# A change to a kernel

A Trainium2 kernel in Tile for eight cores. Each change is traced through the code before it is run; then its result is given, and at the end why.

## The inputs

From the reference program:

~~~python
kernel_name = 'mk_seq_postln_d1_jaxref_r8_811099'
~~~

The reference program's inputs, by name, type and shape, before any split over the cores:

~~~text
L0_attn_x: bfloat16 [8, 512, 128]
L0_attn_proj_mat: bfloat16 [8, 128]
L0_attn_Wq: bfloat16 [128, 128]
L0_attn_bq: bfloat16 [128]
L0_attn_Wk: bfloat16 [128, 128]
L0_attn_bk: bfloat16 [128]
L0_attn_Wv: bfloat16 [128, 128]
L0_attn_bv: bfloat16 [128]
L0_attn_Wo: bfloat16 [128, 128]
L0_attn_bo: bfloat16 [128]
L0_ffn_W1: bfloat16 [8, 128, 512]
L0_ffn_b1: bfloat16 [8, 512]
L0_ffn_W2: bfloat16 [8, 512, 128]
L0_ffn_b2: bfloat16 [8, 128]
L0_ffn_Wr: bfloat16 [128, 8]
L0_ffn_br: bfloat16 [8]
~~~

## The kernel

This version passes the check below.

~~~python
import contextlib
import math
import concourse.bass as bass
import concourse.tile as tile
from concourse import mybir
F32 = mybir.dt.float32
F16 = mybir.dt.float16
BF16 = mybir.dt.bfloat16
I16 = mybir.dt.int16
ALU = mybir.AluOpType
ACTF = mybir.ActivationFunctionType
ENG = mybir.EngineType
MAGIC = 12582912.0
TURN = 65536.0
P_SCALE = 4096.0
Q_SCALE = TURN / (2.0 * math.pi * math.sqrt(8.0)) / P_SCALE
EPS = 1e-5
ORDER = """
sh00:A sh01:A sq00:D ss00:A sq01:G ss01:A ps02:P wm00:P sh02:A ps03:P wm01:P sh03:A sq02:D ss02:A sq03:D ss03:A ps12:P wm02:P
sh12:A ps10:P po0:P sh10:A sq12:D wm03:P ss12:A sq10:D ss10:A oT0:D ps11:P py0:P wm12:P sh11:A bn0:D ps13:P ag0:D wm10:P ss11:A
sq11:D ad0:G pw0:G sh13:A wm11:P ps23:P ss13:A lg0:D sq13:G m80:D x10:D sh23:A mk0:D ps21:P nb0:D pT0:P wm13:P th0:A sq23:D x1T0:A
po1:P sh21:A r0:D ss23:A rB00:P sq21:D rB01:P ss21:A oT1:D ps22:P xr00:D py1:P prT0:P sh22:A ps32:P xr01:D w100:P rT0:A w102:P
ss22:A sq22:G re00:D res0:P w105:P re02:A ps20:P bn1:D w200:P re05:A ag1:D w107:P ad1:G w101:P sh20:A pw1:G re07:D w205:P re01:A
w104:P sq20:G w202:P lg1:D re04:D ss20:A w103:P w106:P sh32:A w207:P m81:D x11:D w201:P re03:A nb1:D po2:P sq32:G mk1:D re06:D
th1:A ss32:A w203:P r1:D oT2:D w206:P w204:P py2:P pT1:P b20:D rB10:P bn2:D x1T1:A rB11:P a20:D ag2:D ps30:P xr10:D d20:G ad2:G
ps31:P p20:G sh30:A prT1:P xr11:D w111:P pw2:G rT1:A w113:P ss30:A re11:D w116:P sq30:G re13:A ps33:P y0:D w112:P re16:A lg2:D
w114:P m82:D x12:D res1:P sh33:A w213:P re14:D w216:P re12:A w115:P sq33:G mk2:D pT2:P nb2:D w214:P sh31:A re15:D w117:P x1T2:A
w110:P th2:A re17:D w212:P sq31:G ss31:A w215:P w211:P re10:A r2:D rB20:P ss33:A rB21:P xr20:D w210:P w217:P po3:P xr21:D b21:D
w123:P oT3:D w126:P a21:D re23:A w124:P d21:G re26:D py3:P p21:G prT2:P re24:A w125:P bn3:D rT2:A w120:P y1:D re25:A w121:P ag3:D
re20:D res2:P ad3:G w224:P re21:A pw3:G w122:P w225:P re22:D w127:P w221:P re27:A w226:P lg3:D m83:D w223:P x13:D w220:P nb3:D
mk3:D pT3:P w222:P th3:A x1T3:D w227:P r3:D rB31:P b22:D prT3:P rB30:P a22:D xr31:D rT3:A d22:G p22:G xr30:D w136:P w134:P re36:A
y2:D w130:P re34:D res3:P re30:A w131:P w236:P re31:D w132:P w137:P re32:A w234:P re37:D w135:P w231:P re35:A w133:P w237:P re33:D
w230:P w232:P w235:P w233:P b23:D a23:D d23:G p23:G y3:D
"""
def input_shard_spec():
    return {"L0_attn_x": (("core_a", "core_b", "hbm"), None, None)}
def kernel(tc, ins, outs):
    nc = tc.nc
    out = outs[0]
    I = {k.split("_", 1)[1]: v for k, v in ins.items()}
    groups = [list(range(8))]
    es = contextlib.ExitStack()
    with es:
        cp = es.enter_context(tc.sbuf_pool(name="const", bufs=1))
        fp = es.enter_context(tc.sbuf_pool(name="feat", bufs=3))
        wp = es.enter_context(tc.sbuf_pool(name="work", bufs=2))
        hp = es.enter_context(tc.sbuf_pool(name="hid", bufs=8))
        pf = es.enter_context(tc.psum_pool(name="pf", bufs=2))
        kpools = contextlib.ExitStack()
        pk = kpools.enter_context(tc.psum_pool(name="pk", bufs=2))
        psm = kpools.enter_context(tc.psum_pool(name="pks", bufs=1))
        x_sb = cp.tile([128, 4, 128], BF16, name="x_sb")
        nc.sync.dma_start(out=x_sb[:], in_=I["attn_x"][0].rearrange("(p t) d -> p t d", t=4))
        w_sb = cp.tile([128, 4, 128], BF16, name="w_sb")
        nc.scalar.dma_start(out=w_sb[:, 0, :], in_=I["attn_Wk"][:, :])
        prep = cp.tile([64, 128], BF16, name="prep")
        nc.sync.dma_start(out=prep[:], in_=I["attn_proj_mat"][:, :].unsqueeze(0).broadcast_to([8, 8, 128]))
        nc.scalar.preload_act_table_set("silu_and_others")
        ident = cp.tile([128, 128], BF16, name="ident")
        nc.gpsimd.memset(ident[:], 1.0)
        nc.gpsimd.affine_select(out=ident[:], in_=ident[:], pattern=[[-1, 128]], compare_op=ALU.is_equal, fill=0.0, base=0, channel_multiplier=1)
        rows = cp.tile([1, 4, 128], BF16, name="rows")
        nc.gpsimd.dma_start(out=rows[:, 0, :], in_=I["attn_bk"][:].unsqueeze(0))
        mask = cp.tile([64, 8], F32, name="mask")
        nc.gpsimd.memset(mask[:], P_SCALE)
        nc.gpsimd.affine_select(out=mask[:], in_=mask[:], pattern=[[-8, 8]], compare_op=ALU.is_ge, fill=0.0, base=0, channel_multiplier=1)
        nc.gpsimd.affine_select(out=mask[:], in_=mask[:], pattern=[[8, 8]], compare_op=ALU.is_ge, fill=0.0, base=7, channel_multiplier=-1)
        nc.sync.dma_start(out=w_sb[:, 1, :], in_=I["attn_Wv"][:, :])
        for i, n in ((1, "attn_bq"), (3, "attn_bo"), (2, "attn_bv")):
            nc.sync.dma_start(out=rows[:, i, :], in_=I[n][:].unsqueeze(0))
        for i, n in ((2, "attn_Wq"), (3, "attn_Wo")):
            nc.sync.dma_start(out=w_sb[:, i, :], in_=I[n][:, :])
        w1 = cp.tile([128, 8, 512], BF16, name="w1")
        w1r = cp.tile([127, 8, 512], BF16, name="w1r")
        w2 = cp.tile([128, 8, 4, 128], BF16, name="w2")
        b2 = cp.tile([8, 128], BF16, name="b2")
        wr = cp.tile([128, 8], BF16, name="wr")
        nc.sync.dma_start(out=wr[:], in_=I["ffn_Wr"][:, :])
        brb = cp.tile([128, 8], BF16, name="brb")
        nc.sync.dma_start(out=brb[:], in_=I["ffn_br"][:].unsqueeze(0).broadcast_to([128, 8]))
        nc.sync.dma_start(out=w1[0:127], in_=I["ffn_W1"][:, 0:127, :].rearrange("e d h -> d e h"))
        nc.sync.dma_start(out=w1r[:], in_=I["ffn_W1"][:, 127, :].unsqueeze(0).broadcast_to([127, 8, 512]))
        nc.sync.dma_start(out=w1[127:128], in_=I["ffn_b1"][:, :].unsqueeze(0))
        nc.sync.dma_start(out=w2[:], in_=I["ffn_W2"][:, :, :].rearrange("e (p c) d -> p e c d", c=4))
        nc.sync.dma_start(out=b2[:], in_=I["ffn_b2"][:, :])
        kT = cp.tile([128, 2, 512], F16, name="kT")
        qT = cp.tile([128, 2, 512], F16, name="qT")
        bdp = cp.tile([128, 8, 128], BF16, name="bdp")
        ones = cp.tile([1, 128], BF16, name="ones")
        wsrc = cp.tile([128, 256], BF16, name="wsrc")
        nc.vector.memset(wsrc[:], 1.0)
        nc.vector.memset(bdp[64:128], MAGIC / 64)
        nc.vector.memset(ones[:], 1.0)
        nc.vector.memset(kT[64:128], 1.0)
        nc.gpsimd.memset(qT[64:128], 1.0)
        mhalf = cp.tile([128, 128], F16, name="mhalf")
        nc.gpsimd.memset(mhalf[:], -0.5)
        pw = cp.tile([128, 1], F32, name="pw")
        nc.gpsimd.memset(pw[:], -0.5)
        x1t = cp.tile([128, 4, 128], F16, name="x1t")
        nc.gpsimd.memset(x1t[:], 1.0)
        kvpad = cp.tile([128, 2, 4, 4, 32], F16, name="kvpad")
        nc.gpsimd.memset(kvpad[:].rearrange("p a b c d -> p (a b c d)"), 0.0)
        cen = cp.tile([128, 128], BF16, name="cen")
        nc.gpsimd.tensor_scalar(out=cen[:], in0=ident[:], scalar1=-1.0 / 128, scalar2=None, op0=ALU.add)
        xin = cp.tile([128, 136], F16, name="xin")
        nc.gpsimd.tensor_copy(out=xin[:, 0:128], in_=ident[:])
        ident16 = xin[:, 0:128]
        woT = cp.tile([128, 136], F16, name="woT")
        xb = cp.tile([128, 4, 128], F16, name="xb")
        xT = cp.tile([128, 4, 128], BF16, name="xT")
        wT = cp.tile([128, 4, 128], BF16, name="wT")
        xTf = xT[:].rearrange("p t q -> p (t q)")
        v_sb = cp.tile([128, 4, 128], F16, name="v_sb")
        sin_s = 2.0 * math.pi / TURN
        half_s = math.pi / TURN
        def sines(ps, n, s_out, u_out, sq):
            w = ps[:].bitcast(I16).rearrange("p (n two) -> p n two", two=2)[:, :, 0]
            hs = wp.tile([128, 1024], F16, name="hs", tag="hs", bufs=4)
            nc.scalar.activation(hs[:, 0:n], w, ACTF.Sin, scale=half_s)
            nc.scalar.activation(s_out, w, ACTF.Sin, scale=sin_s)
            sq.tensor_tensor(out=u_out, in0=hs[:, 0:n], in1=hs[:, 0:n], op=ALU.mult)
        def new_feat():
            return fp.tile([128, 2048], F16, name="fs", tag="fs"), fp.tile([128, 2048], F16, name="fu", tag="fu")
        def project_first(a):
            ps = pk.tile([64, 128], F32, name="pj", tag="kf")
            nc.tensor.matmul(ps[:], wT[:, 0, 64 * a : 64 * a + 64], xTf[:, 0:128], start=True, stop=False)
            nc.tensor.matmul(ps[:], rows[:, 0, 64 * a : 64 * a + 64], ones[:], start=False, stop=True)
            if a == 0:
                nc.scalar.activation(kT[0:64, a, 0:128], ps[:], ACTF.Copy, scale=Q_SCALE)
            else:
                nc.vector.tensor_scalar(out=kT[0:64, a, 0:128], in0=ps[:], scalar1=Q_SCALE, scalar2=None, op0=ALU.mult)
        def project(tgt, wi, bi, a, lo):
            ps = pf.tile([64, 512], F32, name="pj", tag="f")
            nc.tensor.matmul(ps[:, lo:512], wT[:, wi, 64 * a : 64 * a + 64], xTf[:, lo:512], start=True, stop=True)
            nc.vector.tensor_scalar(out=tgt[0:64, a, lo:512], in0=ps[:, lo:512], scalar1=Q_SCALE, scalar2=bias[:, 2 * bi + a : 2 * bi + a + 1], op0=ALU.mult, op1=ALU.add)
        with tc.manual_schedule(engines={ENG.PE, ENG.Activation, ENG.DVE}):
            hot = psm.tile([128, 256], F32, name="hot", tag="misc")
            def heat(n):
                for _ in range(n):
                    nc.tensor.matmul(hot[:], wsrc[:, 0:128], wsrc[:], start=True, stop=True)
            heat(9)
            ptt = psm.tile([128, 8, 128], BF16, name="ptt", tag="kv")
            pt, pt2 = ptt[:, 0:4, :], ptt[:, 4:8, :]
            for t in range(4):
                nc.tensor.transpose(pt[:, t, :], x_sb[:, t, :], ident[:])
            nc.tensor.transpose(pt2[:, 0, :], w_sb[:, 0, :], ident[:])
            heat(2)
            nc.vector.tensor_copy(out=xT[:, 0:1, :], in_=pt[:, 0:1, :])
            nc.scalar.copy(out=wT[:, 0, :], in_=pt2[:, 0, :])
            for j in range(8):
                if j % 3 != 2:
                    nc.vector.tensor_scalar(out=bdp[0:64, j, :], in0=prep[:], scalar1=mask[:, j : j + 1], scalar2=None, op0=ALU.mult)
                else:
                    nc.scalar.activation(bdp[0:64, j, :], prep[:], ACTF.Copy, scale=mask[:, j : j + 1])
            project_first(0)
            project_first(1)
            heat(3)
            nc.vector.tensor_copy(out=xT[:, 1:4, :], in_=pt[:, 1:4, :])
            KF = [new_feat() for _ in range(3)]
            KF.append(None)
            def kmm(ps, t, a, hh):
                nc.tensor.matmul(ps, kT[:, a, 128 * t : 128 * t + 128], bdp[:, 4 * hh : 4 * hh + 4, :], start=True, stop=True)
            def kunit(u):
                ps = pk.tile([128, 1024], F32, name="ps", tag="kf")
                for hh in range(2):
                    kmm(ps[:, 512 * hh : 512 * hh + 512], u // 2, u % 2, hh)
                return ps
            def ksines(u, ps):
                if u // 2 == 3 and u % 2 == 0:
                    KF[3] = new_feat()
                sl = slice(1024 * (u % 2), 1024 * (u % 2) + 1024)
                sines(ps, 1024, KF[u // 2][0][:, sl], KF[u // 2][1][:, sl], nc.vector)
            u0 = []
            for hh in range(2):
                ps = pf.tile([128, 512], F32, name="psf", tag="f")
                kmm(ps[:], 0, 0, hh)
                u0.append(ps)
            KP = {1: kunit(1)}
            for hh in range(2):
                sl = slice(512 * hh, 512 * hh + 512)
                sines(u0[hh], 512, KF[0][0][:, sl], KF[0][1][:, sl], nc.vector)
            pj = pk.tile([128, 1024], F32, name="pj", tag="kf")
            for i in range(2):
                for a in range(2):
                    nc.tensor.matmul(pj[0:64, 2 * i + a : 2 * i + a + 1], rows[:, i, 64 * a : 64 * a + 64], ones[:, 0:1], start=True, stop=True)
            nc.tensor.matmul(pj[:, 4:5], rows[:, 3, :], ones[:, 0:1], start=True, stop=True)
            for a in range(2):
                nc.tensor.matmul(pj[0:64, 512 * a + 128 : 512 * a + 512], wT[:, 0, 64 * a : 64 * a + 64], xTf[:, 128:512], start=True, stop=True)
            bias = cp.tile([64, 4], F32, name="bias")
            nc.vector.tensor_scalar(out=bias[:], in0=pj[0:64, 0:4], scalar1=Q_SCALE, scalar2=None, op0=ALU.mult)
            bocol = cp.tile([128, 1], F32, name="bocol")
            nc.vector.tensor_copy(out=bocol[:], in_=pj[:, 4:5])
            for a in range(2):
                nc.vector.tensor_scalar(out=kT[0:64, a, 128:512], in0=pj[0:64, 512 * a + 128 : 512 * a + 512], scalar1=Q_SCALE, scalar2=bias[:, a : a + 1], op0=ALU.mult, op1=ALU.add)
            for i in (1, 2, 3):
                nc.tensor.transpose(pt2[:, i, :], w_sb[:, i, :], ident[:])
            nc.vector.tensor_copy(out=wT[:, 1:3, :], in_=pt2[:, 1:3, :])
            nc.vector.tensor_copy(out=woT[:, 0:128], in_=pt2[:, 3, :])
            heat(4)
            KP[2] = kunit(2)
            ksines(1, KP[1])
            pv = pf.tile([128, 4, 128], F32, name="pv", tag="f")
            for t in range(4):
                nc.tensor.matmul(pv[:, t, :], xT[:, t, :], wT[:, 1, :], start=True, stop=False, skip_group_check=True)
                nc.tensor.matmul(pv[:, t, :], ones[:], rows[:, 2, :], start=False, stop=True, skip_group_check=True)
            nc.vector.tensor_copy(out=v_sb[:], in_=pv[:])
            KP[3] = kunit(3)
            ksines(2, KP[2])
            heat(4)
            KP[4] = kunit(4)
            kv = psm.tile([128, 2, 128], F32, name="kv", tag="kv")
            def kvmm(u):
                t, a = u // 2, u % 2
                if a == 0:
                    nc.tensor.matmul(kv[:, 0, :], mhalf[:], v_sb[:, t, :], start=(t == 0), stop=False, skip_group_check=True)
                for h in range(8 * a, 8 * a + 8):
                    for c, f in ((0, KF[t][1]), (1, KF[t][0])):
                        nc.tensor.matmul(kv[:, c, 8 * h : 8 * h + 8], f[:, 128 * h : 128 * h + 128], v_sb[:, t, 8 * h : 8 * h + 8],
                                         start=False, stop=(u == 7 or u == 6), skip_group_check=True)
            def router_fold():
                pw3 = pf.tile([128, 8], F32, name="pw3", tag="f")
                nc.tensor.matmul(pw3[:], cen[:], wr[:], start=True, stop=True)
                nc.vector.tensor_copy(out=xin[:, 128:136], in_=pw3[:])
            def router_fold2():
                pw4 = pf.tile([128, 8], F32, name="pw4", tag="f")
                nc.tensor.matmul(pw4[:], w_sb[:, 3, :], xin[:, 128:136], start=True, stop=True)
                nc.vector.tensor_copy(out=woT[:, 128:136], in_=pw4[:])
            def qmm(t, q):
                ps = pf.tile([128, 512], F32, name="psf", tag="f")
                for j in range(4):
                    nc.tensor.matmul(ps[:, 128 * j : 128 * j + 128], bdp[:, 4 * (q % 2) + j, :], qT[:, q // 2, 128 * t : 128 * t + 128], start=True, stop=True)
                return ps
            P = {}
            for u in range(8):
                if 2 <= u <= 6:
                    ksines(u + 1, KP[u + 1])
                if u == 6:
                    for q in range(2):
                        P[0, q] = qmm(0, q)
                heat(4 if u > 0 else 2)
                kvmm(u)
                if 1 <= u <= 3:
                    KP[u + 4] = kunit(u + 4)
                if u in (1, 2):
                    project(qT, 2, 1, u - 1, 0)
                if u == 2:
                    router_fold()
                    nc.vector.tensor_scalar(out=xb[:].rearrange("p t q -> p (t q)"), in0=xTf, scalar1=bocol[:], scalar2=None, op0=ALU.add)
                if u == 3:
                    router_fold2()
                if 3 <= u <= 6:
                    e = 2 * (u - 3)
                    nc.vector.tensor_tensor(out=w1[0:127, e : e + 2], in0=w1[0:127, e : e + 2], in1=w1r[:, e : e + 2], op=ALU.subtract)
            kvc = cp.tile([128, 128], F16, name="kvc")
            for c, sc in ((0, 4.0 / 128), (1, 1.0 / 128)):
                dst = bass.AP(tensor=kvpad[:].tensor, offset=kvpad[:, c, 0, 0, 0:8].offset, ap=[kvpad[:].ap[0], [128, 4], [40, 4], [1, 8]])
                nc.vector.tensor_scalar(out=dst, in0=kv[:, c, :].rearrange("p (g j d) -> p g j d", g=4, j=4), scalar1=sc, scalar2=None, op0=ALU.mult)
            nc.vector.tensor_scalar(out=kvc[:], in0=kv[:, 0, :], scalar1=4.0 / 128, scalar2=None, op0=ALU.mult)
        kpools.close()
        pz_pool = es.enter_context(tc.psum_pool(name="pz", bufs=3))
        patt = es.enter_context(tc.psum_pool(name="patt", bufs=2))
        pacc = es.enter_context(tc.psum_pool(name="pacc", bufs=1))
        T = {}
        OPS = {}
        def op(f):
            OPS[f.__name__] = f
            return f
        def fkey(t):
            if ("fs", t) not in T:
                T["fs", t], T["fu", t] = new_feat()
            return T["fs", t], T["fu", t]
        def phase(t, q):
            w = T["ps", t, q][:].bitcast(I16).rearrange("p (n two) -> p n two", two=2)[:, :, 0]
            return w, slice(512 * q, 512 * q + 512)
        @op
        def ps(e, t, q):
            T["ps", t, q] = qmm(t, q)
        @op
        def sh(e, t, q):
            T["hs", t, q] = wp.tile([128, 512], F16, name="hs5", tag="hs5", bufs=5)
            nc.scalar.activation(T["hs", t, q][:], phase(t, q)[0], ACTF.Sin, scale=half_s)
        @op
        def ss(e, t, q):
            w, sl = phase(t, q)
            nc.scalar.activation(fkey(t)[0][:, sl], w, ACTF.Sin, scale=sin_s)
        @op
        def sq(e, t, q):
            e.tensor_tensor(out=fkey(t)[1][:, 512 * q : 512 * q + 512], in0=T["hs", t, q][:], in1=T["hs", t, q][:], op=ALU.mult)
        @op
        def wm(e, t, q):
            pw_ = pz_pool.tile([128, 512], F32, name="warmq", tag="pz")
            nc.tensor.matmul(pw_[:], mhalf[:], fkey(t)[0][:, 512 * q : 512 * q + 512], start=True, stop=True)
        def copy(e, out, in_):
            if e is nc.scalar:
                e.copy(out=out, in_=in_)
            else:
                e.tensor_copy(out=out, in_=in_)
        @op
        def po(e, t):
            fs, fu = fkey(t)
            p = T["po", t] = patt.tile([128, 128], F32, name="po", tag="att")
            for j in range(4):
                for c, f in ((0, fu), (1, fs)):
                    for g in range(4):
                        h = 4 * g + j
                        nc.tensor.matmul(p[32 * g : 32 * g + 32, :], kvpad[:, c, g, j, :], f[:, 128 * h : 128 * h + 128],
                                         start=(j == 0 and c == 0), stop=False, skip_group_check=True)
            for g in range(4):
                nc.tensor.matmul(p[32 * g : 32 * g + 32, :], kvc[:, 32 * g : 32 * g + 32], mhalf[:], start=False, stop=True, skip_group_check=True)
        @op
        def oT(e, t):
            T["oT", t] = wp.tile([128, 128], F16, name="oT")
            copy(e, T["oT", t][:], T["po", t][:])
        @op
        def py(e, t):
            p = T["py", t] = patt.tile([128, 136], F32, name="py", tag="att")
            nc.tensor.matmul(p[:], xb[:, t, :], xin[:], start=True, stop=False)
            nc.tensor.matmul(p[:], T["oT", t][:], woT[:], start=False, stop=True)
        def bn_(t, k, src):
            T["st", t, k] = wp.tile([128, 6], F32, name="st")
            nc.vector.bn_stats(out=T["st", t, k][:], in_=src)
        def ag_(t, k):
            T["mv", t, k] = wp.tile([128, 2], F32, name="mv", bufs=4)
            nc.vector.bn_aggr(out=T["mv", t, k][:], in_=T["st", t, k][:])
        def ad_(t, k):
            T["rs", t, k] = wp.tile([128, 1], F32, name="rs", bufs=4)
            nc.gpsimd.tensor_scalar(out=T["rs", t, k][:], in0=T["mv", t, k][:, 1:2], scalar1=EPS, scalar2=None, op0=ALU.add)
        def pw_(t, k):
            nc.gpsimd.tensor_tensor(out=T["rs", t, k][:], in0=T["rs", t, k][:], in1=pw[:], op=ALU.pow)
        def norm(t, k, dst, src):
            nc.vector.tensor_scalar(out=dst, in0=src, scalar1=T["mv", t, k][:, 0:1], scalar2=T["rs", t, k][:], op0=ALU.subtract, op1=ALU.mult)
        OPS["bn"] = lambda e, t: bn_(t, 0, T["py", t][:, 0:128])
        OPS["ag"] = lambda e, t: ag_(t, 0)
        OPS["ad"] = lambda e, t: ad_(t, 0)
        OPS["pw"] = lambda e, t: pw_(t, 0)
        OPS["b2"] = lambda e, t: bn_(t, 1, T["acc", t][:])
        OPS["a2"] = lambda e, t: ag_(t, 1)
        OPS["d2"] = lambda e, t: ad_(t, 1)
        OPS["p2"] = lambda e, t: pw_(t, 1)
        @op
        def lg(e, t):
            T["lg", t] = wp.tile([128, 8], F32, name="lg")
            nc.vector.scalar_tensor_tensor(out=T["lg", t][:], in0=T["py", t][:, 128:136], scalar=T["rs", t, 0][:], in1=brb[:], op0=ALU.mult, op1=ALU.add)
        @op
        def x1(e, t):
            T["x1", t] = wp.tile([128, 128], F16, name="x1", bufs=3)
            norm(t, 0, T["x1", t][:], T["py", t][:, 0:128])
        @op
        def pT(e, t):
            T["pT", t] = patt.tile([128, 128], F16, name="pT", tag="att")
            nc.tensor.transpose(T["pT", t][:], T["x1", t][:], ident16)
        @op
        def x1T(e, t):
            copy(e, x1t[0:127, t, :], T["pT", t][0:127, :])
        @op
        def m8(e, t):
            T["m8", t] = wp.tile([128, 8], F32, name="m8")
            nc.vector.max(out=T["m8", t][:], in_=T["lg", t][:])
        @op
        def nb(e, t):
            T["nb", t] = wp.tile([128, 1], F32, name="nb")
            m = T["m8", t]
            nc.vector.tensor_scalar(out=T["nb", t][:], in0=m[:, 0:1], scalar1=m[:, 1:2], scalar2=-0.5, op0=ALU.add, op1=ALU.mult)
        @op
        def mk(e, t):
            T["mk", t] = wp.tile([128, 8], F32, name="mk")
            nc.vector.tensor_scalar(out=T["mk", t][:], in0=T["lg", t][:], scalar1=T["m8", t][:, 1:2], scalar2=0.5, op0=ALU.is_ge, op1=ALU.mult)
        @op
        def th(e, t):
            T["th", t] = wp.tile([128, 8], F32, name="th")
            nc.scalar.activation(T["th", t][:], T["lg", t][:], ACTF.Tanh, bias=T["nb", t][:])
        @op
        def r(e, t):
            T["r", t] = wp.tile([128, 8], F16, name="r")
            nc.vector.scalar_tensor_tensor(out=T["r", t][:], in0=T["th", t][:], scalar=1.0, in1=T["mk", t][:], op0=ALU.add, op1=ALU.mult)
        @op
        def rB(e, t, h):
            p = T["rB", t, h] = pz_pool.tile([128, 4, 128], F32, name="rB", tag="pz")
            for k in range(4):
                i = 4 * h + k
                nc.tensor.matmul(p[:, k, :], T["r", t][:, i : i + 1].broadcast_to([128, 128]), ident16, start=True, stop=True)
        @op
        def xr(e, t, h):
            if ("xr", t) not in T:
                T["xr", t] = wp.tile([128, 8, 128], F16, name="xr")
            nc.vector.tensor_tensor(out=T["xr", t][:, 4 * h : 4 * h + 4, :], in0=T["rB", t, h][:],
                                    in1=x1t[:, t, :].unsqueeze(1).broadcast_to([128, 4, 128]), op=ALU.mult)
        @op
        def prT(e, t):
            T["prT", t] = patt.tile([8, 128], F16, name="prT", tag="att")
            nc.tensor.transpose(T["prT", t][:], T["r", t][:], ident16)
        @op
        def rT(e, t):
            T["rT", t] = wp.tile([8, 128], F16, name="rT")
            copy(e, T["rT", t][:], T["prT", t][:])
        @op
        def res(e, t):
            T["acc", t] = pacc.tile([128, 128], F32, name="acc", tag="acc")
            T["left", t] = 8
            nc.tensor.matmul(T["acc", t][:], ident16, T["x1", t][:], start=True, stop=False, skip_group_check=True)
            nc.tensor.matmul(T["acc", t][:], T["rT", t][:], b2[:], start=False, stop=False, skip_group_check=True)
        @op
        def w1_(e, t, i):
            p = T["pz", t, i] = pz_pool.tile([128, 512], F32, name="pz", tag="pz")
            for c in range(4):
                lw = w1[:, i, :].rearrange("p (h c) -> p c h", c=4)[:, c, :]
                nc.tensor.matmul(p[:, 128 * c : 128 * c + 128], lw, T["xr", t][:, i, :], start=True, stop=True)
        @op
        def re(e, t, i):
            ht = T["ht", t, i] = hp.tile([128, 512], BF16, name="ht", tag="ht")
            if e is nc.scalar:
                e.activation(ht[:], T["pz", t, i][:], ACTF.Relu)
            else:
                e.tensor_scalar(out=ht[:], in0=T["pz", t, i][:], scalar1=0.0, scalar2=None, op0=ALU.max)
        @op
        def w2_(e, t, i):
            T["left", t] -= 1
            for c in range(4):
                nc.tensor.matmul(T["acc", t][:], T["ht", t, i][:, 128 * c : 128 * c + 128], w2[:, i, c, :], start=False,
                                 stop=(c == 3 and T["left", t] == 0), skip_group_check=True)
        OPS["w1"], OPS["w2"] = OPS["w1_"], OPS["w2_"]
        @op
        def y(e, t):
            yt = wp.tile([128, 128], BF16, name="y")
            norm(t, 1, yt[:], T["acc", t][:])
            every = T["every", t]
            inc = cc.remote_dma_broadcast_einops(every[:], yt[:], remote_sem=cc.sems[t], repeat="R p f -> S p R f")
            cc.wait_inc(cc.sems[t], inc, acquire=[every[:]])
            nc.sync.dma_start(out=out[:, :, :].rearrange("r (p t) d -> p t r d", t=4)[:, t], in_=every[:])
        T["ps", 0, 0], T["ps", 0, 1] = P[0, 0], P[0, 1]
        engine = {"P": nc.tensor, "A": nc.scalar, "D": nc.vector, "G": nc.gpsimd}
        for t in range(4):
            T["every", t] = cp.tile([128, 8, 128], BF16, name=f"every{t}")
        cc = es.enter_context(tc.collective(replica_groups=groups, shared_outs=[T["every", t][:] for t in range(4)], sems=4))
        with tc.manual_schedule(engines={ENG.PE, ENG.Activation, ENG.DVE, ENG.Pool}):
            for word in ORDER.split():
                name, e = word.split(":")
                base = next(k for k in sorted(OPS, key=len, reverse=True) if name.startswith(k) and name[len(k) :].isdigit())
                OPS[base](engine[e], *[int(c) for c in name[len(base) :]])
~~~

## The check

Each version is built for the chip and then run in the instruction-level simulator with its race detector on. The run must end, and the outputs must be finite and agree with the reference within bounds. A version can fail by a data race, a semaphore race, a deadlock, NaN or inf, wrong values, a read of memory that it has not written, or a refusal by the build. The simulator fills memory that was never written with NaN and refuses most reads of bytes that still belong to an earlier tile. Tile gives a tile its slot at its first write; tiles of one tag take their slots in the order in which the code first writes them, while other ready work may be reordered; a deadlock over slots is found when the kernel is built.

## Change 1, to the kernel above

~~~diff
--- before.py
+++ after.py
@@ -16,7 +16,7 @@
 Q_SCALE = TURN / (2.0 * math.pi * math.sqrt(8.0)) / P_SCALE
 EPS = 1e-5
 ORDER = """
-sh00:A sh01:A sq00:D ss00:A sq01:G ss01:A ps02:P wm00:P sh02:A ps03:P wm01:P sh03:A sq02:D ss02:A sq03:D ss03:A ps12:P wm02:P
+sh00:A sh01:A sq00:D ss00:A sq01:G ss01:A ps02:P km7:P kv0:D kv1:D wm00:P sh02:A ps03:P wm01:P sh03:A sq02:D ss02:A sq03:D ss03:A ps12:P wm02:P
 sh12:A ps10:P po0:P sh10:A sq12:D wm03:P ss12:A sq10:D ss10:A oT0:D ps11:P py0:P wm12:P sh11:A bn0:D ps13:P ag0:D wm10:P ss11:A
 sq11:D ad0:G pw0:G sh13:A wm11:P ps23:P ss13:A lg0:D sq13:G m80:D x10:D sh23:A mk0:D ps21:P nb0:D pT0:P wm13:P th0:A sq23:D x1T0:A
 po1:P sh21:A r0:D ss23:A rB00:P sq21:D rB01:P ss21:A oT1:D ps22:P xr00:D py1:P prT0:P sh22:A ps32:P xr01:D w100:P rT0:A w102:P
@@ -46,9 +46,9 @@
         wp = es.enter_context(tc.sbuf_pool(name="work", bufs=2))
         hp = es.enter_context(tc.sbuf_pool(name="hid", bufs=8))
         pf = es.enter_context(tc.psum_pool(name="pf", bufs=2))
+        patt = es.enter_context(tc.psum_pool(name="patt", bufs=1))
         kpools = contextlib.ExitStack()
         pk = kpools.enter_context(tc.psum_pool(name="pk", bufs=2))
-        psm = kpools.enter_context(tc.psum_pool(name="pks", bufs=1))
         x_sb = cp.tile([128, 4, 128], BF16, name="x_sb")
         nc.sync.dma_start(out=x_sb[:], in_=I["attn_x"][0].rearrange("(p t) d -> p t d", t=4))
         w_sb = cp.tile([128, 4, 128], BF16, name="w_sb")
@@ -122,41 +122,45 @@
             sq.tensor_tensor(out=u_out, in0=hs[:, 0:n], in1=hs[:, 0:n], op=ALU.mult)
         def new_feat():
             return fp.tile([128, 2048], F16, name="fs", tag="fs"), fp.tile([128, 2048], F16, name="fu", tag="fu")
-        def project_first(a):
-            ps = pk.tile([64, 128], F32, name="pj", tag="kf")
-            nc.tensor.matmul(ps[:], wT[:, 0, 64 * a : 64 * a + 64], xTf[:, 0:128], start=True, stop=False)
-            nc.tensor.matmul(ps[:], rows[:, 0, 64 * a : 64 * a + 64], ones[:], start=False, stop=True)
+        def project_first(a, ps):
+            nc.tensor.matmul(ps, wT[:, 0, 64 * a : 64 * a + 64], xTf[:, 0:128], start=True, stop=False)
+            nc.tensor.matmul(ps, rows[:, 0, 64 * a : 64 * a + 64], ones[:], start=False, stop=True)
             if a == 0:
-                nc.scalar.activation(kT[0:64, a, 0:128], ps[:], ACTF.Copy, scale=Q_SCALE)
+                nc.scalar.activation(kT[0:64, a, 0:128], ps, ACTF.Copy, scale=Q_SCALE)
             else:
-                nc.vector.tensor_scalar(out=kT[0:64, a, 0:128], in0=ps[:], scalar1=Q_SCALE, scalar2=None, op0=ALU.mult)
+                nc.vector.tensor_scalar(out=kT[0:64, a, 0:128], in0=ps, scalar1=Q_SCALE, scalar2=None, op0=ALU.mult)
         def project(tgt, wi, bi, a, lo):
             ps = pf.tile([64, 512], F32, name="pj", tag="f")
             nc.tensor.matmul(ps[:, lo:512], wT[:, wi, 64 * a : 64 * a + 64], xTf[:, lo:512], start=True, stop=True)
             nc.vector.tensor_scalar(out=tgt[0:64, a, lo:512], in0=ps[:, lo:512], scalar1=Q_SCALE, scalar2=bias[:, 2 * bi + a : 2 * bi + a + 1], op0=ALU.mult, op1=ALU.add)
         with tc.manual_schedule(engines={ENG.PE, ENG.Activation, ENG.DVE}):
-            hot = psm.tile([128, 256], F32, name="hot", tag="misc")
+            hot = patt.tile([128, 256], F32, name="hot", tag="att1")
             def heat(n):
                 for _ in range(n):
                     nc.tensor.matmul(hot[:], wsrc[:, 0:128], wsrc[:], start=True, stop=True)
             heat(9)
-            ptt = psm.tile([128, 8, 128], BF16, name="ptt", tag="kv")
-            pt, pt2 = ptt[:, 0:4, :], ptt[:, 4:8, :]
+            pt = patt.tile([128, 4, 128], BF16, name="pt", tag="att0")
+            ptw = pk.tile([128, 128], BF16, name="ptw", tag="kf")
             for t in range(4):
                 nc.tensor.transpose(pt[:, t, :], x_sb[:, t, :], ident[:])
-            nc.tensor.transpose(pt2[:, 0, :], w_sb[:, 0, :], ident[:])
+            nc.tensor.transpose(ptw[:], w_sb[:, 0, :], ident[:])
             heat(2)
             nc.vector.tensor_copy(out=xT[:, 0:1, :], in_=pt[:, 0:1, :])
-            nc.scalar.copy(out=wT[:, 0, :], in_=pt2[:, 0, :])
+            nc.scalar.copy(out=wT[:, 0, :], in_=ptw[:])
             for j in range(8):
                 if j % 3 != 2:
                     nc.vector.tensor_scalar(out=bdp[0:64, j, :], in0=prep[:], scalar1=mask[:, j : j + 1], scalar2=None, op0=ALU.mult)
                 else:
                     nc.scalar.activation(bdp[0:64, j, :], prep[:], ACTF.Copy, scale=mask[:, j : j + 1])
-            project_first(0)
-            project_first(1)
+            pj0 = pk.tile([64, 2, 512], F32, name="pj0", tag="kf")
+            project_first(0, pj0[:, 0, 0:128])
+            project_first(1, pj0[:, 1, 0:128])
+            for a in range(2):
+                nc.tensor.matmul(pj0[:, 1, 256 + a : 257 + a], rows[:, 0, 64 * a : 64 * a + 64], ones[:, 0:1], start=True, stop=True)
             heat(3)
             nc.vector.tensor_copy(out=xT[:, 1:4, :], in_=pt[:, 1:4, :])
+            bias = cp.tile([64, 4], F32, name="bias")
+            nc.vector.tensor_scalar(out=bias[:, 0:2], in0=pj0[:, 1, 256:258], scalar1=Q_SCALE, scalar2=None, op0=ALU.mult)
             KF = [new_feat() for _ in range(3)]
             KF.append(None)
             def kmm(ps, t, a, hh):
@@ -180,36 +184,35 @@
             for hh in range(2):
                 sl = slice(512 * hh, 512 * hh + 512)
                 sines(u0[hh], 512, KF[0][0][:, sl], KF[0][1][:, sl], nc.vector)
-            pj = pk.tile([128, 1024], F32, name="pj", tag="kf")
-            for i in range(2):
-                for a in range(2):
-                    nc.tensor.matmul(pj[0:64, 2 * i + a : 2 * i + a + 1], rows[:, i, 64 * a : 64 * a + 64], ones[:, 0:1], start=True, stop=True)
-            nc.tensor.matmul(pj[:, 4:5], rows[:, 3, :], ones[:, 0:1], start=True, stop=True)
+            pj = pk.tile([64, 2, 512], F32, name="pj", tag="kf")
             for a in range(2):
-                nc.tensor.matmul(pj[0:64, 512 * a + 128 : 512 * a + 512], wT[:, 0, 64 * a : 64 * a + 64], xTf[:, 128:512], start=True, stop=True)
-            bias = cp.tile([64, 4], F32, name="bias")
-            nc.vector.tensor_scalar(out=bias[:], in0=pj[0:64, 0:4], scalar1=Q_SCALE, scalar2=None, op0=ALU.mult)
+                nc.tensor.matmul(pj[:, a, 128:512], wT[:, 0, 64 * a : 64 * a + 64], xTf[:, 128:512], start=True, stop=True)
+                nc.vector.tensor_scalar(out=kT[0:64, a, 128:512], in0=pj[:, a, 128:512], scalar1=Q_SCALE, scalar2=bias[:, a : a + 1], op0=ALU.mult, op1=ALU.add)
+            pt2 = patt.tile([128, 3, 128], BF16, name="pt2", tag="att0")
+            for i in (1, 2, 3):
+                nc.tensor.transpose(pt2[:, i - 1, :], w_sb[:, i, :], ident[:])
+            heat(2)
+            KP[2] = kunit(2)
+            nc.vector.tensor_copy(out=wT[:, 1:3, :], in_=pt2[:, 0:2, :])
+            nc.vector.tensor_copy(out=woT[:, 0:128], in_=pt2[:, 2, :])
+            ksines(1, KP[1])
+            pb = pf.tile([128, 8], F32, name="pb", tag="f")
+            for a in range(2):
+                nc.tensor.matmul(pb[0:64, a : a + 1], rows[:, 1, 64 * a : 64 * a + 64], ones[:, 0:1], start=True, stop=True)
+            nc.tensor.matmul(pb[:, 2:3], rows[:, 3, :], ones[:, 0:1], start=True, stop=True)
             bocol = cp.tile([128, 1], F32, name="bocol")
-            nc.vector.tensor_copy(out=bocol[:], in_=pj[:, 4:5])
-            for a in range(2):
-                nc.vector.tensor_scalar(out=kT[0:64, a, 128:512], in0=pj[0:64, 512 * a + 128 : 512 * a + 512], scalar1=Q_SCALE, scalar2=bias[:, a : a + 1], op0=ALU.mult, op1=ALU.add)
-            for i in (1, 2, 3):
-                nc.tensor.transpose(pt2[:, i, :], w_sb[:, i, :], ident[:])
-            nc.vector.tensor_copy(out=wT[:, 1:3, :], in_=pt2[:, 1:3, :])
-            nc.vector.tensor_copy(out=woT[:, 0:128], in_=pt2[:, 3, :])
-            heat(4)
-            KP[2] = kunit(2)
-            ksines(1, KP[1])
             pv = pf.tile([128, 4, 128], F32, name="pv", tag="f")
             for t in range(4):
                 nc.tensor.matmul(pv[:, t, :], xT[:, t, :], wT[:, 1, :], start=True, stop=False, skip_group_check=True)
                 nc.tensor.matmul(pv[:, t, :], ones[:], rows[:, 2, :], start=False, stop=True, skip_group_check=True)
+            nc.vector.tensor_scalar(out=bias[:, 2:4], in0=pb[0:64, 0:2], scalar1=Q_SCALE, scalar2=None, op0=ALU.mult)
+            nc.vector.tensor_copy(out=bocol[:], in_=pb[:, 2:3])
             nc.vector.tensor_copy(out=v_sb[:], in_=pv[:])
             KP[3] = kunit(3)
             ksines(2, KP[2])
             heat(4)
             KP[4] = kunit(4)
-            kv = psm.tile([128, 2, 128], F32, name="kv", tag="kv")
+            kv = patt.tile([128, 2, 128], F32, name="kv", tag="att0")
             def kvmm(u):
                 t, a = u // 2, u % 2
                 if a == 0:
@@ -238,6 +241,8 @@
                 if u == 6:
                     for q in range(2):
                         P[0, q] = qmm(0, q)
+                if u == 7:
+                    break
                 heat(4 if u > 0 else 2)
                 kvmm(u)
                 if 1 <= u <= 3:
@@ -252,15 +257,10 @@
                 if 3 <= u <= 6:
                     e = 2 * (u - 3)
                     nc.vector.tensor_tensor(out=w1[0:127, e : e + 2], in0=w1[0:127, e : e + 2], in1=w1r[:, e : e + 2], op=ALU.subtract)
-            kvc = cp.tile([128, 128], F16, name="kvc")
-            for c, sc in ((0, 4.0 / 128), (1, 1.0 / 128)):
-                dst = bass.AP(tensor=kvpad[:].tensor, offset=kvpad[:, c, 0, 0, 0:8].offset, ap=[kvpad[:].ap[0], [128, 4], [40, 4], [1, 8]])
-                nc.vector.tensor_scalar(out=dst, in0=kv[:, c, :].rearrange("p (g j d) -> p g j d", g=4, j=4), scalar1=sc, scalar2=None, op0=ALU.mult)
-            nc.vector.tensor_scalar(out=kvc[:], in0=kv[:, 0, :], scalar1=4.0 / 128, scalar2=None, op0=ALU.mult)
         kpools.close()
         pz_pool = es.enter_context(tc.psum_pool(name="pz", bufs=3))
-        patt = es.enter_context(tc.psum_pool(name="patt", bufs=2))
         pacc = es.enter_context(tc.psum_pool(name="pacc", bufs=1))
+        kvc = cp.tile([128, 128], F16, name="kvc")
         T = {}
         OPS = {}
         def op(f):
@@ -273,6 +273,19 @@
         def phase(t, q):
             w = T["ps", t, q][:].bitcast(I16).rearrange("p (n two) -> p n two", two=2)[:, :, 0]
             return w, slice(512 * q, 512 * q + 512)
+        def attps(shape, dt, name):
+            T["natt"] = T.get("natt", 0) + 1
+            return patt.tile(shape, dt, name=name, tag=f"att{(T['natt']) % 2}")
+        @op
+        def km(e, u):
+            kvmm(u)
+        @op
+        def kv_(e, c):
+            dst = bass.AP(tensor=kvpad[:].tensor, offset=kvpad[:, c, 0, 0, 0:8].offset, ap=[kvpad[:].ap[0], [128, 4], [40, 4], [1, 8]])
+            nc.vector.tensor_scalar(out=dst, in0=kv[:, c, :].rearrange("p (g j d) -> p g j d", g=4, j=4), scalar1=(1.0 if c else 4.0) / 128, scalar2=None, op0=ALU.mult)
+            if c == 0:
+                nc.vector.tensor_scalar(out=kvc[:], in0=kv[:, 0, :], scalar1=4.0 / 128, scalar2=None, op0=ALU.mult)
+        OPS["kv"] = kv_
         @op
         def ps(e, t, q):
             T["ps", t, q] = qmm(t, q)
@@ -299,7 +312,7 @@
         @op
         def po(e, t):
             fs, fu = fkey(t)
-            p = T["po", t] = patt.tile([128, 128], F32, name="po", tag="att")
+            p = T["po", t] = attps([128, 128], F32, "po")
             for j in range(4):
                 for c, f in ((0, fu), (1, fs)):
                     for g in range(4):
@@ -314,7 +327,7 @@
             copy(e, T["oT", t][:], T["po", t][:])
         @op
         def py(e, t):
-            p = T["py", t] = patt.tile([128, 136], F32, name="py", tag="att")
+            p = T["py", t] = attps([128, 136], F32, "py")
             nc.tensor.matmul(p[:], xb[:, t, :], xin[:], start=True, stop=False)
             nc.tensor.matmul(p[:], T["oT", t][:], woT[:], start=False, stop=True)
         def bn_(t, k, src):
@@ -348,7 +361,7 @@
             norm(t, 0, T["x1", t][:], T["py", t][:, 0:128])
         @op
         def pT(e, t):
-            T["pT", t] = patt.tile([128, 128], F16, name="pT", tag="att")
+            T["pT", t] = attps([128, 128], F16, "pT")
             nc.tensor.transpose(T["pT", t][:], T["x1", t][:], ident16)
         @op
         def x1T(e, t):
@@ -388,7 +401,7 @@
                                     in1=x1t[:, t, :].unsqueeze(1).broadcast_to([128, 4, 128]), op=ALU.mult)
         @op
         def prT(e, t):
-            T["prT", t] = patt.tile([8, 128], F16, name="prT", tag="att")
+            T["prT", t] = attps([8, 128], F16, "prT")
             nc.tensor.transpose(T["prT", t][:], T["r", t][:], ident16)
         @op
         def rT(e, t):
~~~

### Trace

1. The diff, hunk by hunk.
 - ORDER line 1: adds `km7:P kv0:D kv1:D` after `ps02:P`.
 - Pools: `psm` (tags misc, kv) goes. `patt` with `bufs=1` opens before `pk` and carries the two tags `att0` and `att1`.
 - `project_first` now takes a PSUM view. `hot` is in `att1`, `pt` in `att0`, `ptw` in `kf`, and `pj0` [64,2,512] in `kf`. The K bias columns are `pj0[:, 1, 256:258]`, and `bias[:, 0:2]` is written early.
 - `pj` becomes [64,2,512], `pt2` is in `att0`, and `pb` in `f` feeds `bias[:, 2:4]` and `bocol`. `kv` is in `att0`.
 - The u loop breaks at u == 7, and the kv evacuation leaves the first schedule.
 - The `patt` pool with `bufs=2` goes, and `kvc` is created later. New `attps`, `km` and `kv_`; `po`, `py`, `pT` and `prT` take `tag=f"att{(T['natt']) % 2}"`.

2. PSUM banks. First phase: `pf` 2, `patt` 2 tags × 1, `pk` 2 × two banks ([128,1024] F32 is 4096 B per partition), 8 in all. After `kpools.close()`: `pf` 2, `patt` 2, `pz` 3, `pacc` 1, again 8. The PSUM page of the Trainium skill gives 8 banks of 2 KiB, so it fits.

3. `kf` slots. The first writes run `ptw`, `pj0`, `KP[1]`, `pj`, `KP[2]`. `KP[1]` needs a free slot, and `ptw` ends at `nc.scalar.copy(out=wT[:, 0, :], in_=ptw[:])`. `pj` needs `pj0`, whose last read is the `bias[:, 0:2]` op on DVE, already listed. `KP[2]` can take the slot of `pj`, whose two DVE reads come earlier in the code and depend only on earlier matmuls. No cycle here.

4. Does a later `start=True` spoil `pj0`? `project_first(1, pj0[:, 1, 0:128])` finishes its two-matmul group before columns 256 and 257 are started in the same bank. By the Trainium skill's PSUM page, the first matmul of a group clears bits, not data, so columns 0:128 and 256 keep their values. DVE reads `pj0[:, 1, 0:128]` while PE goes on to write column 256 of that bank; Tile serializes two engines on one bank of a tensor. The suspicion closes.

5. Bias and transposes. `rows[:, 0]` is bk and gives `bias[:, 0:2]`; the `kT` op uses `bias[:, a : a + 1]`, written before it. `pb` columns 0 and 1 come from bq and fill `bias[:, 2:4]`, which `project(qT, 2, 1, u - 1, 0)` reads at 2·1+a. Column 2, from bo, fills `bocol` before `xb` at u = 2. `pt2[:, i - 1, :]` holds Wv, Wq, Wo at 0, 1, 2; the copies 0:2 and 2 match `wT[:, 1:3]` and `woT`. All names and indices agree.

6. `pf` slots. `pb` and `pv` follow the two `u0` halves, read by `sines(u0[hh], ...)` on ACT earlier in that queue. `project` and `router_fold` come after the DVE reads of `pb` and `pv`. Nothing waits backwards.

7. `att0` and `att1` in the first phase. `att0`: `pt`, read last by the `xT[:, 1:4]` copy; then `pt2`, read last by the `woT` copy; then `kv`, first written in `kvmm(0)`. Each release precedes the next write. `att1` holds `hot` up to the `heat(4)` of u = 6.

8. The moved kv tail. At u = 7 the old body did only `heat` and `kvmm(7)`; `ksines(7)` still runs at u = 6. `km7` parses as `km` with 7, and `kv0` as `kv` with 0, since `kv_` does not prefix it. `kv0` writes `kvpad` part 0 and `kvc`, `kv1` part 1, both on DVE after `km7` and ahead of `po0`, the first reader. `KF[3]` sits in the slot that t = 2 takes later, and its last PE read, `km7`, is ahead of that. The values are the same as before.

9. The fixed alternation of `attps`. Does each use find its own tag released by something that does not lie behind it? With `bufs=1`, tile n needs the end of tile n−2. Reading ORDER:
 - n=1 `po0` att1: after `hot`, fine.
 - n=2 `py0` att0: after `kv`, read by `kv0` and `kv1`, fine.
 - n=3 `pT0` att1: `po0` ended by `oT0`, earlier.
 - n=4 `po1` att0: `py0` ended by `x10` (`bn0` and `lg0` before it), earlier.
 - n=5 `py1` att1: `pT0` ended by `x1T0`, earlier.
 - n=6 `prT0` att0: `po1` ended by `oT1`, earlier.
 - n=7 `po2` att1: `py1` ended by `x11`; ORDER has `x11:D w201:P re03:A nb1:D po2:P`, earlier.
 - n=8 `py2` att0: `prT0` ended by `rT0`, earlier.
 - n=9 `pT1` att1: `po2` ended by `oT2`, earlier.
 - n=10 `prT1` att0: needs `py2` ended.

10. `py2` is read by `bn2`, by `lg2` (`in0=T["py", t][:, 128:136]`) and by `x12` (`norm(t, 0, T["x1", t][:], T["py", t][:, 0:128])`). ORDER places `prT1:P` in `ps31:P p20:G sh30:A prT1:P xr11:D w111:P pw2:G rT1:A w113:P ss30:A re11:D`, while `lg2:D w114:P m82:D x12:D` comes a good way later. So `prT1` on PE waits for `x12` on DVE, which is listed after it.

11. Can DVE reach `x12` without PE passing `prT1`? Between them on DVE stand `xr11`, `re11`, `y0` and others. `re11` reads `T["pz", 1, 1]`, which `w111:P` writes, and `w111` follows `prT1` on PE. The block is `tc.manual_schedule(engines={ENG.PE, ENG.Activation, ENG.DVE, ENG.Pool})`, so each of these queues keeps the listed order. The chain is `prT1` (PE) → release of `py2` → `x12` (DVE) → behind `re11` (DVE) → `w111` (PE) → behind `prT1`. That is a cycle, on every schedule.

12. Did the old pool have the same cycle? There both slots served one tag `att`. At `prT1`, `py2` held one and `pT1` the other, and `pT1` ends at `x1T1:A`, listed before `prT1`; its slot was free for use. The parity in the tag name now bars `prT1` from that slot, which is `att1`. This accounts for the passing version.

13. The remaining places. The cycle at n=10 comes before any later use, so later parities do not alter the result. The broadcast, `every` and the `cc.sems` lines are untouched, as are the FFN tiles.

14. Weighing. The moved kv work, the bank sharing and the bias columns close. The single fault is the slot wait of `prT1` on `att0`, certain on every schedule, and a slot deadlock is found when the kernel is built. No race or bad read can be met before it. The forecast is a deadlock reported by the build.

Verdict before the run: it deadlocks (chance of passing: 4 in 100).

### Result

The version deadlocked.

~~~text
concourse.bass_interp.DeadlockException: Deadlock detected!
Tile prT_983 (needed by I-984, InstMatmult from kernel.py::405) is waiting for a slot of tag 'att0' of pool 'patt' (bufs=1); all of that tag's slots are held by py_940.
If the tiles on a line above must be live at the same time, raise bufs= for their tag or give some of them another tag.
Core 0, ins I-987, InstMatmult from kernel.py::421 deadlocked waiting for instruction I-984, InstMatmult from kernel.py::405 to start in instruction I-987
Core 0, ins I-988, InstMatmult from kernel.py::421 deadlocked waiting for instruction I-987, InstMatmult from kernel.py::421 to start in instruction I-988
Core 0, ins I-989, InstMatmult from kernel.py::421 deadlocked waiting for instruction I-988, InstMatmult from kernel.py::421 to start in instruction I-989
Core 0, ins I-993, InstTensorCopy from kernel.py::309 deadlocked waiting for instruction I-984, InstMatmult from kernel.py::405 to complete in instruction I-993
Core 0, ins I-995, InstMatmult from kernel.py::421 deadlocked waiting for instruction I-987, InstMatmult from kernels/tile
~~~

## Trying a fix

Step 10 found it: prT_983 waits for att0, held by py_940, which is py2. Step 12's observation sets the repair: prT1 must be able to take pT1's bank. One tag with two slots supplies that and keeps two banks for every patt tile.

~~~diff
--- before.py
+++ after.py
@@ -47,5 +47,5 @@
         hp = es.enter_context(tc.sbuf_pool(name="hid", bufs=8))
         pf = es.enter_context(tc.psum_pool(name="pf", bufs=2))
-        patt = es.enter_context(tc.psum_pool(name="patt", bufs=1))
+        patt = es.enter_context(tc.psum_pool(name="patt", bufs=2))
         kpools = contextlib.ExitStack()
         pk = kpools.enter_context(tc.psum_pool(name="pk", bufs=2))
@@ -135,10 +135,10 @@
             nc.vector.tensor_scalar(out=tgt[0:64, a, lo:512], in0=ps[:, lo:512], scalar1=Q_SCALE, scalar2=bias[:, 2 * bi + a : 2 * bi + a + 1], op0=ALU.mult, op1=ALU.add)
         with tc.manual_schedule(engines={ENG.PE, ENG.Activation, ENG.DVE}):
-            hot = patt.tile([128, 256], F32, name="hot", tag="att1")
+            hot = patt.tile([128, 256], F32, name="hot", tag="att")
             def heat(n):
                 for _ in range(n):
                     nc.tensor.matmul(hot[:], wsrc[:, 0:128], wsrc[:], start=True, stop=True)
             heat(9)
-            pt = patt.tile([128, 4, 128], BF16, name="pt", tag="att0")
+            pt = patt.tile([128, 4, 128], BF16, name="pt", tag="att")
             ptw = pk.tile([128, 128], BF16, name="ptw", tag="kf")
             for t in range(4):
@@ -189,5 +189,5 @@
                 nc.tensor.matmul(pj[:, a, 128:512], wT[:, 0, 64 * a : 64 * a + 64], xTf[:, 128:512], start=True, stop=True)
                 nc.vector.tensor_scalar(out=kT[0:64, a, 128:512], in0=pj[:, a, 128:512], scalar1=Q_SCALE, scalar2=bias[:, a : a + 1], op0=ALU.mult, op1=ALU.add)
-            pt2 = patt.tile([128, 3, 128], BF16, name="pt2", tag="att0")
+            pt2 = patt.tile([128, 3, 128], BF16, name="pt2", tag="att")
             for i in (1, 2, 3):
                 nc.tensor.transpose(pt2[:, i - 1, :], w_sb[:, i, :], ident[:])
@@ -213,5 +213,5 @@
             heat(4)
             KP[4] = kunit(4)
-            kv = patt.tile([128, 2, 128], F32, name="kv", tag="att0")
+            kv = patt.tile([128, 2, 128], F32, name="kv", tag="att")
             def kvmm(u):
                 t, a = u // 2, u % 2
@@ -275,6 +275,5 @@
             return w, slice(512 * q, 512 * q + 512)
         def attps(shape, dt, name):
-            T["natt"] = T.get("natt", 0) + 1
-            return patt.tile(shape, dt, name=name, tag=f"att{(T['natt']) % 2}")
+            return patt.tile(shape, dt, name=name, tag="att")
         @op
         def km(e, u):
~~~

At prT1, py2 holds one slot and pT1 has released the other through x1T1, so the wait ends. Early on, hot holds one slot while pt, pt2 and kv take turns in the other; po0 can follow hot. From there the lifetimes match the passing kernel. PSUM stays at 2+2+4 and then 2+2+3+1 banks. The remaining risk is a race or wrong value in the moved key work that the deadlock hid, which looks small. Chance of passing: 89 in 100.

The patched version passed the check.

The run confirms that the build orders every instruction and that the outputs agree; the patched version was not run on a chip. The patch cures the fault for the check. It gives up the fixed alternation between `att0` and `att1`, and with it the separate tag names of the first phase, but keeps the bank sharing, the early bias columns and `km7`, `kv0` and `kv1` in `ORDER`. No other place shows a need for mending.

## Why change 1 failed

The deciding rule comes from the code and the message: a tag with one slot is free only once the last access to its tile, here the read by `x12`, has finished, and under `manual_schedule` a reader on one of the engines in `engines=` cannot move ahead of work listed before it on its engine. Before the change both slots served the one tag `att`, so a new tile could take whichever was free, however long the other stayed held.

On a chip. The build stops while the instructions are being ordered, so no program exists and nothing reaches a chip.

The trace in hindsight. The forecast was right. Steps 9 to 11 decided it: the call count and the chain of waits both hold. Step 12 explains rightly why the old shared tag escaped, and the passing run with one tag and two slots bears it out.

The build stopped at the slot that the trace named. The doubts closed on the banks, the bias columns and the moved `km7`, `kv0` and `kv1` were not settled by that run; the patched version keeps those lines and passes the check.

To carry over. When the slots of one tag are split into single-slot tags handed out in a fixed turn, follow every tile's last reader through the fixed per-engine order, and check that it can run without the next tile of the same tag or anything that waits behind that tile's first write. A reader listed later on another engine is harmless if nothing it needs lies behind that write.
